# A change to a kernel

A Trainium2 kernel in raw Bass. Each change is traced through the code before it is run; then its result is given, and at the end why.

## The inputs

The reference program's inputs, by name, type and shape:

~~~text
L0_attn_x: float32 [4, 256, 512]
L0_attn_Wq: float32 [512, 512]
L0_attn_Wk: float32 [128, 512]
L0_attn_Wv: float32 [128, 512]
L0_attn_Wo: float32 [512, 512]
L0_ffn_W1: float32 [512, 2048]
L0_ffn_fc1_bias: float32 [2048]
L0_ffn_W2: float32 [2048, 512]
L0_ffn_fc2_bias: float32 [512]
L1_attn_w_qkv: float32 [768, 512]
L1_attn_b_qkv: float32 [768]
L1_attn_w_dense: float32 [512, 512]
L1_attn_b_dense: float32 [512]
L1_ffn_w12: float32 [1024, 512]
L1_ffn_b12: float32 [1024]
L1_ffn_w3: float32 [512, 512]
L1_ffn_b3: float32 [512]
~~~

## The kernel

This version passes the check below. Parts that the changes do not touch are left out, as marked.

~~~python
from contextlib import ExitStack
import numpy as np
import concourse.bass as bass
from concourse import mybir
F32 = mybir.dt.float32
F32R = mybir.dt.float32r
BF16 = mybir.dt.bfloat16
ALU = mybir.AluOpType
ACT = mybir.ActivationFunctionType
AX = mybir.AxisListType
P = 128
B, T, D = 4, 256, 512
HD = 16
NH, NKV = 32, 8
REP = NH // NKV
KT = D // P
QKV = (NH + 2 * NKV) * HD
S = 4
UH = NH // S
TT = T // P
NT = B * TT
HALF = B * T // 2
HT = HALF // P
ROWS = 96
MROW = 4 * HD
EPS = 1e-5
SCALES = (1.0 / 4.0, 1.0 / 16.0)
MASKED = -1e38
CHUNKS = (2048 // P, 512 // P)
ACC = (0, 1, 2, 6)
RAW = 3
BESIDE = 9
HID = (5, 4, 3, 7)
def parts(x):
    count = KT * (x[1] + 1) if x[0] == "up" else 4
    return [("part", x, p) for p in range(count - 1)] + [x]
def woven(main, side, ahead=0):
    o, done = [], 0
    for k, x in enumerate(main):
        o.append(x)
        want = len(side) * max(k + 1 - ahead, 0) // (len(main) - ahead)
        o += side[done:want]
        done = want
    return o
def attention_start(L):
    n0, u0 = B * L, B * S * L
    first = L == 0
    o = [("ln", n0), ("xn", n0, 0), ("xn", n0, 1), ("store_xn", n0)]
    if first:
        o += [("split", L, "attn", 2), ("stats", L, 1), ("split", L, "attn", 0), ("rstd", L, 1)]
    o += [("ln", n0 + 1)]
    for pair in (2, 0):
        o += parts(("qkv", n0, pair)) + [("store", n0, pair)]
    o += [("load_km", n0, 0), ("load_q", n0, 0), ("load_q", n0, 1)]
    if first:
        o += [("split", L, "attn", 1), ("stats", L, 2), ("rstd", L, 2)]
    o += parts(("qkv", n0, 1)) + [("store", n0, 1), ("load_ke", n0, 0)]
    if first:
        o += [("load_q", n0, 2), ("load_q", n0, 3), ("load_km", n0, 1), ("load_ke", n0, 1)]
    o += [("xn", n0 + 1, 0), ("xn", n0 + 1, 1), ("store_xn", n0 + 1), ("v", n0)]
    if first:
        o += [("stats", L, 3), ("rstd", L, 3)]
    for pair, u in ((0, u0), (1, u0 + 1)):
        proj = parts(("qkv", n0 + 1, pair)) + [("store", n0 + 1, pair)]
        ms = [("m", u, i) for i in range(8)]
        o += woven(ms, proj) if first else proj + ms
        if pair == 0:
            o += [("split", L, "attn", 3)] if first else [("load_km", n0, 1), ("load_ke", n0, 1)]
    k = o.index(("m", u0 + 1, 2))
    o = o[:k] + [("mt", u0), ("mrow", u0)] + o[k:]
    return o + ([("split", L, "attn", 4)] if first else [("load_q", n0, 2), ("load_q", n0, 3)])
def beside_units(n, L):
    b = n - B * L
    more = b < B - 1
    at = {(s, i): [] for s in range(S) for i in range(8)}
    def place(s, i, steps):
        for k, x in enumerate(steps):
            place_at = (s + (i + k) // 8, (i + k) % 8)
            at[place_at].append(x)
        return place_at
    def project(s, i, pair):
        end = place(s, i, parts(("qkv", n + 1, pair)))
        at[end].append(("store", n + 1, pair))
    if b > 0:
        place(0, 2, [("v", n)])
    if more:
        project(0, 2, 2)
        if b > 0:
            place(0, 0, parts(("qkv", n + 1, 0))[2:])
            at[0, 1].append(("store", n + 1, 0))
            project(2, 2, 1)
    if b > 0:
        place(0, 6, parts(("wo", n - 1, 0)))
        place(1, 1, parts(("wo", n - 1, 1)))
    if b + 2 < B:
        if L == 1:
            at[1, 5].append(("stats", L, b + 2))
            at[2, 0].append(("rstd", L, b + 2))
        at[2, 6].append(("ln", n + 2))
        at[3, 1].append(("xn", n + 2, 0))
        at[3, 4] += [("xn", n + 2, 1), ("store_xn", n + 2)]
        place(3, 6, parts(("qkv", n + 2, 0))[:2])
    if not more:
        at[2, 3].append(("split", L, "up", 0))
        at[2, 5].append(("split", L, "up", 1))
        at[2, 7].append(("split", L, "down", 0))
        place(3, 0, parts(("up", L, 0)))
        if L == 0:
            place(3, 4, parts(("up", L, 1)))
    return at
def attention_order(L):
    n0, u0, u1 = B * L, B * S * L, B * S * (L + 1)
    o = []
    for u in range(u0, u1):
        n, s = divmod(u, S)
        b = n - n0
        more = b < B - 1
        if s == 0:
            beside = beside_units(n, L)
        for i in range(8):
            if i == 0:
                if s == 0 and b > 0:
                    o += [("load_ke", n, 1), ("load_q", n, 3)]
                if s > 1 and more:
                    o += [("load_q", n + 1, s - 1)]
                if s == 2 and more:
                    o += [("load_km", n + 1, 1), ("load_ke", n + 1, 0)]
                if s > 0 and not more:
                    o += [("load_xf", L, s - 1)]
            o += [("st", u, i)]
            if u + 2 < u1:
                o += [("m", u + 2, i)]
            if i == 1 and u > u0:
                o += [("pv", u - 1, 1)]
            if i == 2 and u + 1 < u1:
                o += [("mt", u + 1), ("mrow", u + 1)]
            if i == 7 and s == 0 and more:
                o += [("load_km", n + 1, 0)]
            if i == 0 and s == 1 and more:
                o += [("load_q", n + 1, 0)]
            if i in (2, 3, 4, 5) and u > u0:
                o += [("norm", u - 1, i - 2)]
            if i == 5:
                o += [("pv", u, 0)]
            o += beside[s, i]
    o += [("load_xf", L, 3), ("pv", u1 - 1, 1)]
    o += [("norm", u1 - 1, k) for k in range(4)]
    o += [("hidden", L, 0), ("wo", n0 + B - 1, 0), ("wo", n0 + B - 1, 1)]
    return o + ([("up", L, 1)] if L == 1 else [])
def ffn_order(L):
    C = CHUNKS[L]
    first = 2 * C - BESIDE
    cut = L == 0
    o, late = [], []
    for c in range(2 * C + 1):
        part = []
# ... lines 157 to 164 left out
        if c >= 1:
# ... lines 166 to 168 left out
            if (c - 1) % C == C - 1:
                h = (c - 1) // C
                part += [("add", L, h)]
                if L == 1:
                    part += [("out", h)]
                elif h == 0:
                    part += [(kind, 1, b) for b in range(2) for kind in ("stats", "rstd")]
        if c + 1 < 2 * C:
            part += [("split", L, "down", c + 1)]
        if L == 0 and c % 4 == 2 and c < 20:
            part += [("split", 1, "attn", c // 4)]
        if cut:
            late += part
# ... lines 182 to 188 left out
def program_order():
    o = [("stats", 0, 0), ("rstd", 0, 0)] + attention_start(0)
    for L in range(2):
        o += attention_order(L) + ffn_order(L)
    return o
def work_banks(order, wk):
    bank, before, last, taken = {}, {}, {}, set()
    beside, recent = False, [3, 4, 5, 7]
    for step in order:
# ... lines 198 to 207 left out
            bank[x], before[x] = k, last.get(k)
            last[k] = x
            taken.add(k)
        if step in wk:
            taken.remove(bank[step])
            recent.remove(bank[step])
            recent.append(bank[step])
    return bank, before
def numbered(order, *kinds):
    return {x: k for k, x in enumerate(x for x in order if x[0] in kinds)}
def build(nc, x_in, attn_w, up_w, down_w, up_b, qkv_b, out_b, rope, out):
    order = program_order()
    wk = numbered(order, "m", "mt", "xn", "qkv", "v", "wo")
    cp = numbered(order, "xn", "qkv")
    sp = numbered(order, "split")
    stg = numbered(order, "store")
    stt = numbered(order, "stats")
    lns = numbered(order, "ln")
    ups = numbered(order, "up")
    downs = numbered(order, "down")
    adds = numbered(order, "add")
    bank_of, before = work_banks(order, wk)
# ... lines 230 to 237 left out
    hips = {x: k for k, x in enumerate(x for x in order if x[0] == "qkv" and x[1] >= B)}
    qscr = nc.dram_tensor("q_parts", (2 * B, S, 2 * HD, UH * T), F32, kind="Internal").ap()
    kscr = nc.dram_tensor("k_parts", (2 * B, 4, HD, NKV * T), F32, kind="Internal").ap()
    xscr = nc.dram_tensor("xn_parts", (2, 2, P, 2 * KT, HALF), F32, kind="Internal").ap()
    with ExitStack() as ctx:
        def sb(name, shape, dt=F32):
            return ctx.enter_context(nc.sbuf_tensor(name, shape, dt))
        def sem(name):
            return ctx.enter_context(nc.semaphore(name))
        banks = ctx.enter_context(nc.psum_tensor("banks", [P, 8, 512], F32))
# ... lines 248 to 253 left out
        xn = sb("xn", [P, TT, D])
# ... lines 255 to 272 left out
        table = sb("table", [P, 2, T])
        bias_qkv = sb("bias_qkv", [P, QKV // P])
        bias_up = sb("bias_up", [P, 24])
        bias_out = sb("bias_out", [P, 2, D], F32R)
        ones = sb("ones", [P, P], F32R)
        ident = sb("ident", [P, P])
        identb = sb("identb", [P, P], BF16)
# ... lines 280 to 287 left out
        rstd = sb("rstd", [P, NT])
# ... lines 289 to 291 left out
        bias_raw = probs[:, 0:2, :]
        hid_f = hid[:, 0]
        gate_f = hid[:, 1]
        x_loaded = [sem(f"x_loaded{b}") for b in range(B)]
        c_loaded = sem("c_loaded")
        made = sem("made")
        identb_made = sem("identb_made")
        bias_split = sem("bias_split")
        raw_loaded = [sem(f"raw_loaded{k}") for k in range(RAW)]
# ... lines 301 to 308 left out
        wk_emptied = sem("wk_emptied")
# ... lines 310 to 334 left out
        lo_done = sem("lo_done")
        bias_added = sem("bias_added")
        down_done = sem("down_done")
        added = sem("added")
        out_done = sem("out_done")
        def st_index(u, i):
            return 8 * u + i
        def unit(u):
            n, s = divmod(u, S)
            return n, s, s // 2
        def stores_in(layers, slot):
            return sum(k % 2 == slot for x, k in stg.items() if x[1] < B * layers)
        def work_bank(x):
            return bank_of[x]
        def last_fill(x, b):
            return [y for y in order[:order.index(x)] if bank_of.get(y) == b][-1]
        def stat_tiles(x):
            return range(TT * x[2], TT * x[2] + TT)
        def piece(L, what, k):
            if what == "attn":
                if k < 3:
                    to = [w_qkv[:, h, k, :, :] for h in range(2)]
                else:
                    to = [w_out[:, h, 2 * (k - 3):2 * (k - 3) + 2, :] for h in range(2)]
                return attn_w[L][:, k * 1024:(k + 1) * 1024], 1024, [y.rearrange("p k n -> p (k n)") for y in to]
            c = k % CHUNKS[L]
            if what == "up":
                n = 512 * (L + 1)
                return up_w[L][c], n, [w_up[:, k % 2, h, 0:n] for h in range(2)]
            return down_w[L][c], 512, [w_down[:, k % 2, h, :] for h in range(2)]
        def wait_weights_free(eng, L, what, k):
            if what == "attn" and L == 1:
                eng.wait_ge(wk_filled, wk[("wo", B - 1, 1)] + 1)
            if what == "up" and L == 1 and k < 2:
                eng.wait_ge(down_done, 2 * CHUNKS[0])
            if what == "up" and ups[("up", L, k)] >= 2:
                eng.wait_ge(up_done, ups[("up", L, k)] - 1)
            if what == "down" and downs[("down", L, k)] >= 2:
                eng.wait_ge(down_done, downs[("down", L, k)] - 1)
        IDENT, ZEROED, ONES_V, M_ROWS, ALL_MADE = 2, 3, 5, 6, 13
        block = ctx.enter_context(nc.Block())
        @block.sync
        def _(sp_):
            for b in range(B):
                if b == 2:
                    sp_.wait_ge(raw_loaded[2], 16)
                sp_.dma_start(x_res[:, TT * b:TT * b + TT, :],
                              x_in[b].rearrange("(t p) d -> p t d", p=P)).then_inc(x_loaded[b], 16)
            for dst, src in ((table[:, :, :], rope), (bias_qkv[:, :], qkv_b), (bias_up[:, :], up_b)):
                sp_.dma_start(dst, src).then_inc(c_loaded, 16)
            sp_.wait_ge(made, ZEROED)
            for row in (0, 32):
                sp_.dma_start(bias_raw[row:row + 2, :, :], out_b).then_inc(c_loaded, 16)
            for x in order:
                if x[0] == "store_xn":
                    n = x[1]
                    L, b = divmod(n, B)
                    sp_.wait_ge(wk_emptied, wk[("xn", n, 1)] + 1)
                    if n >= 1:
                        sp_.wait_ge(xn_stored, 16 * n)
                    sp_.dma_start(xscr[L, b // 2, :, :, (b % 2) * T:(b % 2) * T + T],
                                  xnT[:, :, :, :].rearrange("p h k t -> p (h k) t").bitcast(F32)).then_inc(xn_stored, 16)
                if x[0] == "store":
                    _, n, pair = x
                    k = stg[x]
                    if n < B:
                        sp_.wait_ge(wk_emptied, wk[("qkv", n, pair)] + 1)
                    else:
                        sp_.wait_ge(rot_lo, hips[("qkv", n, pair)] + 1)
                    if pair < 2:
                        for j in range(2):
                            dst = qscr[n, 2 * pair + j].rearrange("(h d) (g t) -> (d g) h t", h=2, g=UH)
                            sp_.dma_start(dst, stage[:, k % 2, :, j, :].bitcast(F32)).then_inc(staged[k % 2], 16)
                    else:
                        for j in range(2):
# ... lines 410 to 422 left out
                if x[0] in ("load_km", "load_ke"):
# ... lines 424 to 430 left out
                    elif n:
                        sp_.wait_ge(st_filled, st_index(S * (n - 1) + 2 * f + 1, 7) + 1)
                    sp_.dma_start(buf[0:4 * HD, 4 * f:4 * f + 4, :].rearrange("p g t -> p (g t)").bitcast(F32),
                                  kscr[n].rearrange("q d x -> (q d) x")[:, g]).then_inc(done, 16)
                if x[0] == "mrow":
                    u = x[1]
                    n, s, f = unit(u)
                    sp_.wait_ge(wk_emptied, wk[("mt", u)] + 1)
                    sp_.dma_start(big[MROW:MROW + 1, s, :, :].bitcast(F32),
                                  max_t[:, u % 2, :].bitcast(F32)).then_inc(m_loaded[s], 16)
                if x[0] == "load_xf":
                    _, L, e = x
                    h, part = divmod(e, 2)
                    sp_.wait_ge(xn_stored, 16 * B * (L + 1))
                    sp_.wait_ge(st_filled, st_index(S * (B * L + B - 1) + e, 7) + 1)
                    for rows in (slice(0, 64), slice(64, P)):
                        sp_.dma_start(big[rows, e, :, :].rearrange("p g t -> p (g t)").bitcast(F32),
# ... lines 448 to 458 left out
        def _(pool):
            def load(k, x):
                src, n, _ = piece(*x[1:])
                pool.dma_start(raw[:, k % RAW, 0:n], src).then_inc(raw_loaded[k % RAW], 16)
# ... lines 463 to 495 left out
            def in_order():
                pool.wait_ge(*last[0])
            for x in order:
# ... lines 499 to 509 left out
                if x[0] == "qkv" and x[1] >= B:
# ... lines 511 to 514 left out
                    if hips[x]:
                        pool.wait_ge(rot_done, hips[x])
                    in_order()
                    nc.gpsimd.tensor_tensor(rot_a[:, 0:w, :], qkv_v[:, 0:w, :],
                                            table[:, 0:1, :].to_broadcast([P, w, T]), ALU.mult).then_inc(rot_cos, 1)
                    last[0] = (rot_cos, hips[x] + 1)
                    pool.wait_ge(rot_hi, hips[x] + 1)
                    in_order()
                    nc.gpsimd.tensor_tensor(stage[:, k % 2, 1, 0:w, :], rot_b[:, 0:w, :],
                                            stage[:, k % 2, 0, 0:w, :].bitcast(F32), ALU.subtract).then_inc(rot_lo, 1)
                    last[0] = (rot_lo, hips[x] + 1)
        @block.tensor
        def _(pe):
            def work(x):
                k, y = bank_of[x], before[x]
                if y:
                    pe.wait_ge(wk_emptied, wk[y] + 1)
                if k == 7 and (not y or units_done[x] > units_done[y]):
                    pe.wait_ge(o_turned, units_done[x])
                if k in (4, 5) and y and hidden_done[x] > hidden_done[y]:
                    pe.wait_ge(lo_done, hidden_done[x])
                return k
            def three(out_ap, lhs, rhs, first, last, **kw):
                for j, (a, b_) in enumerate(((0, 0), (1, 0), (0, 1))):
                    mm = nc.tensor.matmul(out_ap, lhs(a), rhs(b_), start=first and j == 0, stop=last and j == 2, **kw)
                return mm
            pe.wait_ge(made, IDENT)
            for step in order:
# ... lines 543 to 547 left out
                def mine(groups):
                    w = len(groups) // count
                    return groups if part is None else groups[part * w:part * w + w]
                if x[0] == "xn":
# ... lines 552 to 554 left out
                    for c in range(KT):
                        mm = nc.tensor.transpose(banks[:, k, c * P:c * P + P], xn[:, t, c * P:c * P + P], ident[:, :])
                    mm.then_inc(wk_filled, 1)
                if x[0] == "qkv":
                    _, n, pair = x
                    k = work(x) if opens else work_bank(x)
                    if opens:
                        pe.wait_ge(wk_emptied, wk[("xn", n, 1)] + 1)
                        pe.wait_ge(lo_split, sp[("split", n // B, "attn", pair)] + 1)
                    for j, c in mine([(j, c) for j in range(2) for c in range(KT)]):
                        mm = three(banks[:, k, j * T:j * T + T],
                                   lambda h: w_qkv[:, h, pair, c, j * P:j * P + P], lambda h: xnT[:, h, c, :],
                                   c == 0, c == KT - 1)
                    if closes:
                        mm.then_inc(wk_filled, 1)
                if x[0] == "v":
                    n = x[1]
# ... lines 572 to 576 left out
                if x[0] == "m":
# ... lines 578 to 592 left out
                    if n >= B:
                        diagonal = banks[:, k, :].rearrange("p (r t) -> p r t", r=2)[:, :, t * P:t * P + P]
                        mm = nc.tensor.matmul(diagonal, identb[:, :], mask_qk[:, None, :].to_broadcast([P, 2, P]),
                                              start=False, stop=True, skip_group_check=True)
                    mm.then_inc(wk_filled, 1)
                if x[0] == "mt":
                    u = x[1]
                    n, s, f = unit(u)
                    k = work(x)
                    pe.wait_ge(wk_emptied, wk[("m", u, 7)] + 1)
                    for t in range(TT):
                        mm = nc.tensor.transpose(banks[0:UH, k, t * P:t * P + P], neg_max[:, s, t, :], ident[:, :])
                    mm.then_inc(wk_filled, 1)
                if x[0] == "st":
                    _, u, i = x
# ... lines 608 to 612 left out
                    if k == 0:
                        pe.wait_ge(made, ALL_MADE)
                    if x == ("st", B * S, 0):
                        pe.wait_ge(added, NT)
                    if i == 0:
                        pe.wait_ge(m_loaded[s], 16 * (n + 1))
                        pe.wait_ge(ke_loaded[f], 16 * (n + 1))
# ... lines 620 to 631 left out
                if x[0] == "pv":
# ... lines 633 to 637 left out
                    if x == ("pv", B * S, 0):
                        pe.wait_ge(added, NT)
                    if x == ("pv", B * S + 1, 0):
                        pe.wait_ge(wk_emptied, wk[last_fill(x, 7)] + 1)
                    if t == 0 and s == 0:
                        pe.wait_ge(wk_emptied, wk[("v", n)] + 1)
                    for g in range(4):
                        o = banks[32 * g:32 * g + 32, 6 + u % 2, :]
                        p_ = probs[:, 4 * t + g, :]
# ... lines 647 to 663 left out
                if x[0] == "up":
# ... lines 665 to 667 left out
                    if opens:
                        pe.wait_ge(lo_split, sp[("split", L, "up", c)] + 1)
                        if c % CHUNKS[L] == 0:
                            pe.wait_ge(xf_loaded[h], 64 * (L + 1))
                        if c < 2:
                            for k in hid_banks:
                                pe.wait_ge(wk_emptied, wk[last_fill(x, k)] + 1)
                            if 7 in hid_banks:
                                pe.wait_ge(o_turned, B * S * (L + 1))
                        else:
# ... lines 678 to 684 left out
                    if closes:
                        mm.then_inc(up_done, 1)
                if x[0] == "bias":
                    _, L, h = x
                    if h == 0:
                        pe.wait_ge(exp_done, 8 * B * S * (L + 1))
                        pe.wait_ge(o_turned, B * S * (L + 1))
                    else:
                        pe.wait_ge(added, 4 * (2 * L + h))
                    pe.wait_ge(bias_split, 1)
                    for t in range(HT):
                        nc.tensor.matmul(banks[:, ACC[t], :], ones[:, :], bias_out[:, L, :],
                                         start=True, stop=False, skip_group_check=True)
                if x[0] == "down":
                    _, L, c = x
                    if opens:
                        pe.wait_ge(lo_split, sp[("split", L, "down", c)] + 1)
                        pe.wait_ge(lo_done, downs[x] + 1)
                    for t in mine(range(HT)):
                        mm = three(banks[:, ACC[t], :], lambda h: hid_part[L][h][:, c % 2, t * P:t * P + P],
                                   lambda h: w_down[:, c % 2, h, :], False, c % CHUNKS[L] == CHUNKS[L] - 1,
                                   skip_group_check=True)
                    if closes:
                        mm.then_inc(down_done, 1)
        @block.scalar
        def _(act):
            copies = 0
            for x in order:
# ... lines 713 to 732 left out
                if x[0] == "qkv":
# ... lines 734 to 738 left out
                    if n < B:
                        if k >= 2:
                            act.wait_ge(staged[k % 2], 32 * (k // 2))
                        ins = nc.scalar.copy(stage[:, k % 2, 0, 0:w, :], bank[:, 0:w, :])
                    else:
                        if hips[x]:
                            act.wait_ge(rot_cos, hips[x])
                            act.wait_ge(wk_emptied, wk[next(y for y, k_ in hips.items() if k_ == hips[x] - 1)] + 1)
                        for j in range(w):
                            ins = nc.scalar.activation(qkv_v[:, j, :], bank[:, j, :], ACT.Identity,
                                                       bias=bias_qkv[:, 2 * pair + j:2 * pair + j + 1])
                    if pair == 2:
                        if n % B:
                            act.wait_ge(wk_filled, wk[("v", n - 1)] + 1)
                        elif n:
                            act.wait_ge(wk_filled, wk[("v", n - 1)] + 1)
                        if n < B:
                            ins = nc.scalar.copy(v_t[:, :], bank[:, 1, :])
                        else:
                            ins = nc.scalar.activation(v_t[:, :], bank[:, 1, :], ACT.Identity, bias=bias_qkv[:, 5:6])
                    ins.then_inc(wk_copied, 1)
                    if n >= B:
                        act.wait_ge(rot_done, hips[x] + 1)
                        act.wait_ge(staged[k % 2], 32 * (k // 2))
                        nc.scalar.copy(stage[:, k % 2, 0, 0:w, :], rot_b[:, 0:w, :]).then_inc(rot_hi, 1)
                if x[0] == "st":
# ... lines 765 to 785 left out
                if x[0] == "hidden":
                    _, L, c = x
                    k = ups[("up", L, c)]
                    hid_hi = hid_part[L][0]
                    act.wait_ge(up_done, k + 1)
                    act.wait_ge(c_loaded, 80)
                    cc = c % CHUNKS[L]
                    if c == 0:
                        act.wait_ge(pv_done, 2 * B * S * (L + 1) - 1)
                    if c == 0 and L == 1:
                        for e in range(2):
                            act.wait_ge(staged[e], 32 * stores_in(L + 1, e))
                    if L == 0:
                        bias = bias_up[:, cc:cc + 1]
# ... lines 800 to 814 left out
        def _(dve):
            steps = [0]
            def link(ins):
                steps[0] += 1
                ins.then_inc(stat_steps, 1)
                dve.wait_ge(stat_steps, steps[0])
            for x in order:
# ... lines 822 to 841 left out
                if x[0] == "rstd":
# ... lines 843 to 848 left out
                    link(nc.vector.tensor_tensor(rs1[:, t], rs1[:, t], var_e[:, t], ALU.mult))
                    link(nc.vector.tensor_scalar(rs1[:, t], rs1[:, t], -0.5, 1.5, ALU.mult, ALU.add))
                    link(nc.vector.tensor_tensor(rstd[:, t], rs0[:, t], rs1[:, t], ALU.mult))
                    if x == ("rstd", 0, B - 1):
                        nc.vector.tensor_copy(identb[:, :], ident[:, :]).then_inc(identb_made, 1)
                        dve.wait_ge(c_loaded, 80)
                        link(nc.vector.tensor_copy(bias_out[:, :, :], bias_raw[:, :, :]))
                        nc.vector.tensor_tensor(bias_out[32:64, :, :], bias_raw[32:64, :, :],
                                                bias_out[32:64, :, :].bitcast(F32), ALU.subtract).then_inc(bias_split, 1)
                if x[0] == "ln":
                    n = x[1]
                    for t in range(TT):
                        tile = TT * (n % B) + t
                        if n:
                            dve.wait_ge(wk_filled, wk[("xn", n - 1, t)] + 1)
                        nc.vector.tensor_scalar(xn[:, t, :], x_res[:, tile, :], mv[:, tile, 0:1], rstd[:, tile:tile + 1],
                                                ALU.subtract, ALU.mult).then_inc(ln_done, 1)
                if x[0] == "xn":
                    _, n, t = x
                    dve.wait_ge(wk_copied, cp[x] + 1)
                    nc.vector.tensor_tensor(xnT[:, 1, :, t * P:t * P + P],
                                            banks[:, work_bank(x), :].rearrange("p (k t) -> p k t", k=KT),
                                            xnT[:, 0, :, t * P:t * P + P].bitcast(F32), ALU.subtract).then_inc(wk_emptied, 1)
                if x[0] == "qkv":
                    _, n, pair = x
                    k = stg[("store", n, pair)]
                    w = 2 if pair < 2 else 1
                    dve.wait_ge(wk_copied, cp[x] + 1)
                    if n < B:
                        bank = banks[:, work_bank(x), :].rearrange("p (j t) -> p j t", j=2)
                        nc.vector.tensor_tensor(stage[:, k % 2, 1, 0:w, :], bank[:, 0:w, :],
                                                stage[:, k % 2, 0, 0:w, :].bitcast(F32), ALU.subtract).then_inc(wk_emptied, 1)
                    else:
                        if hips[x]:
                            dve.wait_ge(rot_lo, hips[x])
                        other = table[:, 1:2, :]
                        nc.vector.tensor_tensor(rot_b[0:64, 0:w, :], qkv_v[64:P, 0:w, :],
                                                other[64:P].to_broadcast([64, w, T]), ALU.mult).then_inc(rot_sin, 1)
                        nc.vector.tensor_tensor(rot_b[64:P, 0:w, :], qkv_v[0:64, 0:w, :],
                                                other[0:64].to_broadcast([64, w, T]), ALU.mult).then_inc(wk_emptied, 1)
                        dve.wait_ge(rot_sin, hips[x] + 1)
                        dve.wait_ge(wk_emptied, wk[x] + 1)
                        dve.wait_ge(rot_cos, hips[x] + 1)
                        nc.vector.tensor_tensor(rot_b[:, 0:w, :], rot_b[:, 0:w, :], rot_a[:, 0:w, :],
                                                ALU.add).then_inc(rot_done, 1)
                if x[0] == "v":
                    n = x[1]
                    dve.wait_ge(wk_filled, wk[x] + 1)
                    if n == 0:
                        dve.wait_ge(made, ONES_V)
                    if n:
                        dve.wait_ge(pv_done, 2 * S * n)
                    nc.vector.tensor_copy(v_sb[:, :, :, 0:HD],
                                          banks[:, work_bank(x), 0:TT * P].rearrange("p (t g d) -> p t g d", t=TT, g=NKV)
                                          ).then_inc(wk_emptied, 1)
                if x[0] == "m":
                    _, u, i = x
# ... lines 906 to 950 left out
                if x[0] == "hidden":
# ... lines 952 to 962 left out
                    if k >= 2:
                        dve.wait_ge(down_done, k - 1)
                    nc.vector.tensor_tensor(hid_lo[:, c % 2, :], hid_f[:, c % 2, :], hid_hi[:, c % 2, :].bitcast(F32),
                                            ALU.subtract).then_inc(lo_done, 1)
                if x[0] == "add":
                    _, L, h = x
                    dve.wait_ge(down_done, downs[("down", L, (h + 1) * CHUNKS[L] - 1)] + 1)
                    for t in range(HT):
                        nc.vector.tensor_tensor(x_res[:, HT * h + t, :], x_res[:, HT * h + t, :], banks[:, ACC[t], :],
                                                ALU.add).then_inc(added, 1)
_PERM_HEAD = [[4 * (4 * (s // 2) + g) + 2 * (s % 2) + r for g in range(4) for r in range(2)] for s in range(S)]
def _layouts(i):
    def q_rows(head_row):
        return np.array([head_row(_PERM_HEAD[s][h]) + d for s in range(S) for d in range(HD) for h in range(UH)])
    def kd(base):
        return np.array([base(g) + d for d in range(HD) for g in range(NKV)])
    def gd(base):
        return np.array([base(g) + d for g in range(NKV) for d in range(HD)])
    def by_part(w):
        return w.T.reshape(KT, P, -1).transpose(1, 0, 2)
# ... lines 983 to 990 left out
    attn = [np.concatenate([by_part(w).reshape(P, KT, 3, 2 * P).transpose(0, 2, 1, 3).reshape(P, -1),
                            o.reshape(P, -1)], 1) for w, o in zip((w0, w1), outs)]
# ... lines 993 to 996 left out
    up_b = np.concatenate([i["L0_ffn_fc1_bias"].reshape(-1, P), i["L1_ffn_b12"].reshape(-1, P)]).T
    zero = np.zeros(D, np.float32)
    out_b = np.stack([np.stack([i["L0_ffn_fc2_bias"], i["L1_ffn_b3"]]), np.stack([zero, i["L1_attn_b_dense"]])])
# ... lines 1000 to 1002 left out
    row = np.arange(P) // 8
    rope = np.stack([cos[row % 8], np.where((row < 8)[:, None], sin[row % 8], -sin[row % 8])], 1).astype(np.float32)
# ... lines 1005 to 1008 left out
def kernel(**inputs):
    import concourse.bacc as _bacc
    from concourse.bass_utils import run_bass_kernel_spmd as _run
    nc = _bacc.Bacc("TRN2", target_bir_lowering=False, num_devices=1)
    arrays = _layouts({k: np.asarray(v) for k, v in inputs.items()})
    a = {k: nc.dram_tensor(f"in_{k}", v.shape, F32, kind="ExternalInput").ap() for k, v in arrays.items()}
    out = nc.dram_tensor("out", (B, T, D), F32, kind="ExternalOutput").ap()
    build(nc, a["x"], [a["attn0"], a["attn1"]], [a["up0"], a["up1"]], [a["down0"], a["down1"]],
          a["up_b"], a["qkv_b"], a["out_b"], a["rope"], out)
    r = _run(nc, [{f"in_{k}": v for k, v in arrays.items()}], core_ids=[0])
    return r.results[0]["out"]
~~~

## The check

Each version is built for the chip and then run in the instruction-level simulator with its race detector on. The run must end, and the outputs must be finite and agree with the reference within bounds. A version can fail by a data race, a semaphore race, a deadlock, NaN or inf, wrong values, a read of memory that it has not written, or a refusal by the build. The simulator fills memory that was never written with NaN and refuses most reads of bytes that still belong to an earlier tile.

## Change 1, to the kernel above

~~~diff
--- before.py
+++ after.py
@@ -34,6 +34,11 @@
 def parts(x):
     count = KT * (x[1] + 1) if x[0] == "up" else 4
     return [("part", x, p) for p in range(count - 1)] + [x]
+def project(n, pair):
+    x = ("qkv", n, pair)
+    return parts(x) + [("drain", x)] + ([("round", x)] if n >= B else []) + [("store", n, pair)]
+def transposed(n):
+    return [("xn", n, 0), ("xn", n, 1), ("drain", ("xn", n, 0)), ("drain", ("xn", n, 1)), ("store_xn", n)]
 def woven(main, side, ahead=0):
     o, done = [], 0
     for k, x in enumerate(main):
@@ -45,23 +50,21 @@
 def attention_start(L):
     n0, u0 = B * L, B * S * L
     first = L == 0
-    o = [("ln", n0), ("xn", n0, 0), ("xn", n0, 1), ("store_xn", n0)]
+    o = [("ln", n0)] + transposed(n0)
     if first:
         o += [("split", L, "attn", 2), ("stats", L, 1), ("split", L, "attn", 0), ("rstd", L, 1)]
     o += [("ln", n0 + 1)]
     for pair in (2, 0):
-        o += parts(("qkv", n0, pair)) + [("store", n0, pair)]
+        o += project(n0, pair)
     o += [("load_km", n0, 0), ("load_q", n0, 0), ("load_q", n0, 1)]
     if first:
-        o += [("split", L, "attn", 1), ("stats", L, 2), ("rstd", L, 2)]
-    o += parts(("qkv", n0, 1)) + [("store", n0, 1), ("load_ke", n0, 0)]
+        o += [("split", L, "attn", 1)]
+    o += project(n0, 1) + [("load_ke", n0, 0)]
     if first:
         o += [("load_q", n0, 2), ("load_q", n0, 3), ("load_km", n0, 1), ("load_ke", n0, 1)]
-    o += [("xn", n0 + 1, 0), ("xn", n0 + 1, 1), ("store_xn", n0 + 1), ("v", n0)]
-    if first:
-        o += [("stats", L, 3), ("rstd", L, 3)]
+    o += transposed(n0 + 1) + [("v", n0)]
     for pair, u in ((0, u0), (1, u0 + 1)):
-        proj = parts(("qkv", n0 + 1, pair)) + [("store", n0 + 1, pair)]
+        proj = project(n0 + 1, pair)
         ms = [("m", u, i) for i in range(8)]
         o += woven(ms, proj) if first else proj + ms
         if pair == 0:
@@ -78,35 +81,27 @@
             place_at = (s + (i + k) // 8, (i + k) % 8)
             at[place_at].append(x)
         return place_at
-    def project(s, i, pair):
-        end = place(s, i, parts(("qkv", n + 1, pair)))
-        at[end].append(("store", n + 1, pair))
     if b > 0:
-        place(0, 2, [("v", n)])
+        place(0, 3, [("v", n)])
     if more:
-        project(0, 2, 2)
+        place(0, 2, project(n + 1, 2))
         if b > 0:
-            place(0, 0, parts(("qkv", n + 1, 0))[2:])
-            at[0, 1].append(("store", n + 1, 0))
-            project(2, 2, 1)
+            place(0, 0, project(n + 1, 0)[2:])
+            place(2, 2, project(n + 1, 1))
     if b > 0:
         place(0, 6, parts(("wo", n - 1, 0)))
         place(1, 1, parts(("wo", n - 1, 1)))
     if b + 2 < B:
-        if L == 1:
-            at[1, 5].append(("stats", L, b + 2))
-            at[2, 0].append(("rstd", L, b + 2))
+        at[1, 5].append(("stats", L, b + 2))
+        at[2, 0].append(("rstd", L, b + 2))
         at[2, 6].append(("ln", n + 2))
-        at[3, 1].append(("xn", n + 2, 0))
-        at[3, 4] += [("xn", n + 2, 1), ("store_xn", n + 2)]
+        place(3, 1, transposed(n + 2))
         place(3, 6, parts(("qkv", n + 2, 0))[:2])
     if not more:
         at[2, 3].append(("split", L, "up", 0))
         at[2, 5].append(("split", L, "up", 1))
         at[2, 7].append(("split", L, "down", 0))
-        place(3, 0, parts(("up", L, 0)))
-        if L == 0:
-            place(3, 4, parts(("up", L, 1)))
+        place(3, 0, parts(("up", L, 0))[:4])
     return at
 def attention_order(L):
     n0, u0, u1 = B * L, B * S * L, B * S * (L + 1)
@@ -143,7 +138,10 @@
             if i == 5:
                 o += [("pv", u, 0)]
             o += beside[s, i]
-    o += [("load_xf", L, 3), ("pv", u1 - 1, 1)]
+    rest = parts(("up", L, 0))[4:] if L == 1 else parts(("up", L, 1))
+    if L == 0:
+        o += rest[:1]
+    o += [("load_xf", L, 3), ("pv", u1 - 1, 1)] + rest[1 - L:]
     o += [("norm", u1 - 1, k) for k in range(4)]
     o += [("hidden", L, 0), ("wo", n0 + B - 1, 0), ("wo", n0 + B - 1, 1)]
     return o + ([("up", L, 1)] if L == 1 else [])
@@ -171,10 +169,10 @@
                 part += [("add", L, h)]
                 if L == 1:
                     part += [("out", h)]
-                elif h == 0:
-                    part += [(kind, 1, b) for b in range(2) for kind in ("stats", "rstd")]
         if c + 1 < 2 * C:
             part += [("split", L, "down", c + 1)]
+        if L == 0 and C < c < C + 5:
+            part += [(("stats", "rstd")[(c - C - 1) % 2], 1, (c - C - 1) // 2)]
         if L == 0 and c % 4 == 2 and c < 20:
             part += [("split", 1, "attn", c // 4)]
         if cut:
@@ -208,16 +206,19 @@
             bank[x], before[x] = k, last.get(k)
             last[k] = x
             taken.add(k)
-        if step in wk:
-            taken.remove(bank[step])
-            recent.remove(bank[step])
-            recent.append(bank[step])
+        if step[0] == "drain" or step in wk and step[0] not in ("xn", "qkv"):
+            x = step[1] if step[0] == "drain" else step
+            taken.remove(bank[x])
+            recent.remove(bank[x])
+            recent.append(bank[x])
     return bank, before
 def numbered(order, *kinds):
     return {x: k for k, x in enumerate(x for x in order if x[0] in kinds)}
 def build(nc, x_in, attn_w, up_w, down_w, up_b, qkv_b, out_b, rope, out):
     order = program_order()
     wk = numbered(order, "m", "mt", "xn", "qkv", "v", "wo")
+    em = {x: k for k, x in enumerate(x[1] if x[0] == "drain" else x for x in order
+                                     if x[0] in ("m", "mt", "v", "wo", "drain"))}
     cp = numbered(order, "xn", "qkv")
     sp = numbered(order, "split")
     stg = numbered(order, "store")
@@ -293,6 +294,7 @@
         hid_f = hid[:, 0]
         gate_f = hid[:, 1]
         x_loaded = [sem(f"x_loaded{b}") for b in range(B)]
+        bias_loaded = sem("bias_loaded")
         c_loaded = sem("c_loaded")
         made = sem("made")
         identb_made = sem("identb_made")
@@ -335,6 +337,7 @@
         lo_done = sem("lo_done")
         bias_added = sem("bias_added")
         down_done = sem("down_done")
+        acc_filled = sem("acc_filled")
         added = sem("added")
         out_done = sem("out_done")
         def st_index(u, i):
@@ -375,30 +378,33 @@
         block = ctx.enter_context(nc.Block())
         @block.sync
         def _(sp_):
-            for b in range(B):
-                if b == 2:
-                    sp_.wait_ge(raw_loaded[2], 16)
+            def load_x(b):
                 sp_.dma_start(x_res[:, TT * b:TT * b + TT, :],
                               x_in[b].rearrange("(t p) d -> p t d", p=P)).then_inc(x_loaded[b], 16)
-            for dst, src in ((table[:, :, :], rope), (bias_qkv[:, :], qkv_b), (bias_up[:, :], up_b)):
-                sp_.dma_start(dst, src).then_inc(c_loaded, 16)
+            load_x(0)
+            load_x(1)
             sp_.wait_ge(made, ZEROED)
             for row in (0, 32):
-                sp_.dma_start(bias_raw[row:row + 2, :, :], out_b).then_inc(c_loaded, 16)
+                sp_.dma_start(bias_raw[row:row + 2, :, :], out_b).then_inc(bias_loaded, 16)
             for x in order:
                 if x[0] == "store_xn":
                     n = x[1]
                     L, b = divmod(n, B)
-                    sp_.wait_ge(wk_emptied, wk[("xn", n, 1)] + 1)
+                    sp_.wait_ge(wk_emptied, em[("xn", n, 1)] + 1)
                     if n >= 1:
                         sp_.wait_ge(xn_stored, 16 * n)
                     sp_.dma_start(xscr[L, b // 2, :, :, (b % 2) * T:(b % 2) * T + T],
                                   xnT[:, :, :, :].rearrange("p h k t -> p (h k) t").bitcast(F32)).then_inc(xn_stored, 16)
+                    if n == 1:
+                        load_x(2)
+                        load_x(3)
+                        for dst, src in ((table[:, :, :], rope), (bias_qkv[:, :], qkv_b), (bias_up[:, :], up_b)):
+                            sp_.dma_start(dst, src).then_inc(c_loaded, 16)
                 if x[0] == "store":
                     _, n, pair = x
                     k = stg[x]
                     if n < B:
-                        sp_.wait_ge(wk_emptied, wk[("qkv", n, pair)] + 1)
+                        sp_.wait_ge(wk_emptied, em[("qkv", n, pair)] + 1)
                     else:
                         sp_.wait_ge(rot_lo, hips[("qkv", n, pair)] + 1)
                     if pair < 2:
@@ -435,7 +441,7 @@
                 if x[0] == "mrow":
                     u = x[1]
                     n, s, f = unit(u)
-                    sp_.wait_ge(wk_emptied, wk[("mt", u)] + 1)
+                    sp_.wait_ge(wk_emptied, em[("mt", u)] + 1)
                     sp_.dma_start(big[MROW:MROW + 1, s, :, :].bitcast(F32),
                                   max_t[:, u % 2, :].bitcast(F32)).then_inc(m_loaded[s], 16)
                 if x[0] == "load_xf":
@@ -518,6 +524,11 @@
                     nc.gpsimd.tensor_tensor(rot_a[:, 0:w, :], qkv_v[:, 0:w, :],
                                             table[:, 0:1, :].to_broadcast([P, w, T]), ALU.mult).then_inc(rot_cos, 1)
                     last[0] = (rot_cos, hips[x] + 1)
+                if x[0] == "round":
+                    x = x[1]
+                    _, n, pair = x
+                    w = 2 if pair < 2 else 1
+                    k = stg[("store", n, pair)]
                     pool.wait_ge(rot_hi, hips[x] + 1)
                     in_order()
                     nc.gpsimd.tensor_tensor(stage[:, k % 2, 1, 0:w, :], rot_b[:, 0:w, :],
@@ -528,7 +539,7 @@
             def work(x):
                 k, y = bank_of[x], before[x]
                 if y:
-                    pe.wait_ge(wk_emptied, wk[y] + 1)
+                    pe.wait_ge(wk_emptied, em[y] + 1)
                 if k == 7 and (not y or units_done[x] > units_done[y]):
                     pe.wait_ge(o_turned, units_done[x])
                 if k in (4, 5) and y and hidden_done[x] > hidden_done[y]:
@@ -559,7 +570,7 @@
                     _, n, pair = x
                     k = work(x) if opens else work_bank(x)
                     if opens:
-                        pe.wait_ge(wk_emptied, wk[("xn", n, 1)] + 1)
+                        pe.wait_ge(wk_emptied, em[("xn", n, 1)] + 1)
                         pe.wait_ge(lo_split, sp[("split", n // B, "attn", pair)] + 1)
                     for j, c in mine([(j, c) for j in range(2) for c in range(KT)]):
                         mm = three(banks[:, k, j * T:j * T + T],
@@ -599,7 +610,7 @@
                     u = x[1]
                     n, s, f = unit(u)
                     k = work(x)
-                    pe.wait_ge(wk_emptied, wk[("m", u, 7)] + 1)
+                    pe.wait_ge(wk_emptied, em[("m", u, 7)] + 1)
                     for t in range(TT):
                         mm = nc.tensor.transpose(banks[0:UH, k, t * P:t * P + P], neg_max[:, s, t, :], ident[:, :])
                     mm.then_inc(wk_filled, 1)
@@ -613,7 +624,7 @@
                     if k == 0:
                         pe.wait_ge(made, ALL_MADE)
                     if x == ("st", B * S, 0):
-                        pe.wait_ge(added, NT)
+                        pe.wait_ge(added, NT - 1)
                     if i == 0:
                         pe.wait_ge(m_loaded[s], 16 * (n + 1))
                         pe.wait_ge(ke_loaded[f], 16 * (n + 1))
@@ -638,9 +649,9 @@
                     if x == ("pv", B * S, 0):
                         pe.wait_ge(added, NT)
                     if x == ("pv", B * S + 1, 0):
-                        pe.wait_ge(wk_emptied, wk[last_fill(x, 7)] + 1)
+                        pe.wait_ge(wk_emptied, em[last_fill(x, 7)] + 1)
                     if t == 0 and s == 0:
-                        pe.wait_ge(wk_emptied, wk[("v", n)] + 1)
+                        pe.wait_ge(wk_emptied, em[("v", n)] + 1)
                     for g in range(4):
                         o = banks[32 * g:32 * g + 32, 6 + u % 2, :]
                         p_ = probs[:, 4 * t + g, :]
@@ -671,7 +682,7 @@
                             pe.wait_ge(xf_loaded[h], 64 * (L + 1))
                         if c < 2:
                             for k in hid_banks:
-                                pe.wait_ge(wk_emptied, wk[last_fill(x, k)] + 1)
+                                pe.wait_ge(wk_emptied, em[last_fill(x, k)] + 1)
                             if 7 in hid_banks:
                                 pe.wait_ge(o_turned, B * S * (L + 1))
                         else:
@@ -689,10 +700,10 @@
                     if h == 0:
                         pe.wait_ge(exp_done, 8 * B * S * (L + 1))
                         pe.wait_ge(o_turned, B * S * (L + 1))
-                    else:
-                        pe.wait_ge(added, 4 * (2 * L + h))
                     pe.wait_ge(bias_split, 1)
                     for t in range(HT):
+                        if h == 1:
+                            pe.wait_ge(added, HT * 2 * L + t + 1)
                         nc.tensor.matmul(banks[:, ACC[t], :], ones[:, :], bias_out[:, L, :],
                                          start=True, stop=False, skip_group_check=True)
                 if x[0] == "down":
@@ -704,6 +715,8 @@
                         mm = three(banks[:, ACC[t], :], lambda h: hid_part[L][h][:, c % 2, t * P:t * P + P],
                                    lambda h: w_down[:, c % 2, h, :], False, c % CHUNKS[L] == CHUNKS[L] - 1,
                                    skip_group_check=True)
+                        if c % CHUNKS[L] == CHUNKS[L] - 1 and t < HT - 1:
+                            mm.then_inc(acc_filled, 1)
                     if closes:
                         mm.then_inc(down_done, 1)
         @block.scalar
@@ -743,7 +756,7 @@
                     else:
                         if hips[x]:
                             act.wait_ge(rot_cos, hips[x])
-                            act.wait_ge(wk_emptied, wk[next(y for y, k_ in hips.items() if k_ == hips[x] - 1)] + 1)
+                            act.wait_ge(wk_emptied, em[next(y for y, k_ in hips.items() if k_ == hips[x] - 1)] + 1)
                         for j in range(w):
                             ins = nc.scalar.activation(qkv_v[:, j, :], bank[:, j, :], ACT.Identity,
                                                        bias=bias_qkv[:, 2 * pair + j:2 * pair + j + 1])
@@ -757,7 +770,11 @@
                         else:
                             ins = nc.scalar.activation(v_t[:, :], bank[:, 1, :], ACT.Identity, bias=bias_qkv[:, 5:6])
                     ins.then_inc(wk_copied, 1)
-                    if n >= B:
+                if x[0] == "round":
+                        x = x[1]
+                        _, n, pair = x
+                        k = stg[("store", n, pair)]
+                        w = 2 if pair < 2 else 1
                         act.wait_ge(rot_done, hips[x] + 1)
                         act.wait_ge(staged[k % 2], 32 * (k // 2))
                         nc.scalar.copy(stage[:, k % 2, 0, 0:w, :], rot_b[:, 0:w, :]).then_inc(rot_hi, 1)
@@ -788,7 +805,7 @@
                     k = ups[("up", L, c)]
                     hid_hi = hid_part[L][0]
                     act.wait_ge(up_done, k + 1)
-                    act.wait_ge(c_loaded, 80)
+                    act.wait_ge(c_loaded, 48)
                     cc = c % CHUNKS[L]
                     if c == 0:
                         act.wait_ge(pv_done, 2 * B * S * (L + 1) - 1)
@@ -849,12 +866,6 @@
                     link(nc.vector.tensor_tensor(rs1[:, t], rs1[:, t], var_e[:, t], ALU.mult))
                     link(nc.vector.tensor_scalar(rs1[:, t], rs1[:, t], -0.5, 1.5, ALU.mult, ALU.add))
                     link(nc.vector.tensor_tensor(rstd[:, t], rs0[:, t], rs1[:, t], ALU.mult))
-                    if x == ("rstd", 0, B - 1):
-                        nc.vector.tensor_copy(identb[:, :], ident[:, :]).then_inc(identb_made, 1)
-                        dve.wait_ge(c_loaded, 80)
-                        link(nc.vector.tensor_copy(bias_out[:, :, :], bias_raw[:, :, :]))
-                        nc.vector.tensor_tensor(bias_out[32:64, :, :], bias_raw[32:64, :, :],
-                                                bias_out[32:64, :, :].bitcast(F32), ALU.subtract).then_inc(bias_split, 1)
                 if x[0] == "ln":
                     n = x[1]
                     for t in range(TT):
@@ -863,13 +874,15 @@
                             dve.wait_ge(wk_filled, wk[("xn", n - 1, t)] + 1)
                         nc.vector.tensor_scalar(xn[:, t, :], x_res[:, tile, :], mv[:, tile, 0:1], rstd[:, tile:tile + 1],
                                                 ALU.subtract, ALU.mult).then_inc(ln_done, 1)
-                if x[0] == "xn":
+                if x[0] == "drain" and x[1][0] == "xn":
+                    x = x[1]
                     _, n, t = x
                     dve.wait_ge(wk_copied, cp[x] + 1)
                     nc.vector.tensor_tensor(xnT[:, 1, :, t * P:t * P + P],
                                             banks[:, work_bank(x), :].rearrange("p (k t) -> p k t", k=KT),
                                             xnT[:, 0, :, t * P:t * P + P].bitcast(F32), ALU.subtract).then_inc(wk_emptied, 1)
-                if x[0] == "qkv":
+                if x[0] == "drain" and x[1][0] == "qkv":
+                    x = x[1]
                     _, n, pair = x
                     k = stg[("store", n, pair)]
                     w = 2 if pair < 2 else 1
@@ -879,6 +892,7 @@
                         nc.vector.tensor_tensor(stage[:, k % 2, 1, 0:w, :], bank[:, 0:w, :],
                                                 stage[:, k % 2, 0, 0:w, :].bitcast(F32), ALU.subtract).then_inc(wk_emptied, 1)
                     else:
+                        dve.wait_ge(c_loaded, 48)
                         if hips[x]:
                             dve.wait_ge(rot_lo, hips[x])
                         other = table[:, 1:2, :]
@@ -887,7 +901,7 @@
                         nc.vector.tensor_tensor(rot_b[64:P, 0:w, :], qkv_v[0:64, 0:w, :],
                                                 other[0:64].to_broadcast([64, w, T]), ALU.mult).then_inc(wk_emptied, 1)
                         dve.wait_ge(rot_sin, hips[x] + 1)
-                        dve.wait_ge(wk_emptied, wk[x] + 1)
+                        dve.wait_ge(wk_emptied, em[x] + 1)
                         dve.wait_ge(rot_cos, hips[x] + 1)
                         nc.vector.tensor_tensor(rot_b[:, 0:w, :], rot_b[:, 0:w, :], rot_a[:, 0:w, :],
                                                 ALU.add).then_inc(rot_done, 1)
@@ -895,6 +909,11 @@
                     n = x[1]
                     dve.wait_ge(wk_filled, wk[x] + 1)
                     if n == 0:
+                        nc.vector.tensor_copy(identb[:, :], ident[:, :]).then_inc(identb_made, 1)
+                        dve.wait_ge(bias_loaded, 32)
+                        link(nc.vector.tensor_copy(bias_out[:, :, :], bias_raw[:, :, :]))
+                        nc.vector.tensor_tensor(bias_out[32:64, :, :], bias_raw[32:64, :, :],
+                                                bias_out[32:64, :, :].bitcast(F32), ALU.subtract).then_inc(bias_split, 1)
                         dve.wait_ge(made, ONES_V)
                     if n:
                         dve.wait_ge(pv_done, 2 * S * n)
@@ -966,8 +985,11 @@
                                             ALU.subtract).then_inc(lo_done, 1)
                 if x[0] == "add":
                     _, L, h = x
-                    dve.wait_ge(down_done, downs[("down", L, (h + 1) * CHUNKS[L] - 1)] + 1)
                     for t in range(HT):
+                        if t < HT - 1:
+                            dve.wait_ge(acc_filled, (HT - 1) * adds[x] + t + 1)
+                        else:
+                            dve.wait_ge(down_done, downs[("down", L, (h + 1) * CHUNKS[L] - 1)] + 1)
                         nc.vector.tensor_tensor(x_res[:, HT * h + t, :], x_res[:, HT * h + t, :], banks[:, ACC[t], :],
                                                 ALU.add).then_inc(added, 1)
 _PERM_HEAD = [[4 * (4 * (s // 2) + g) + 2 * (s % 2) + r for g in range(4) for r in range(2)] for s in range(S)]
~~~

### Trace

1. Diff hunks, in order.
 - `project(n, pair)` returns the parts, the qkv step, a `drain`, a `round` when n >= B, then `store`. `transposed(n)` does the same for xn.
 - `attention_start` uses both, and drops stats/rstd of batches 2 and 3.
 - `beside_units`: `place(0, 2, project(n + 1, 2))`, `place(0, 0, project(n + 1, 0)[2:])`, `place(2, 2, project(n + 1, 1))`; v moves to (0, 3); L0 stats/rstd for b+2; `up` is cut to four parts.
 - `attention_order` appends the remaining `up` parts; `ffn_order` spreads the L1 stats.
 - `work_banks` frees xn/qkv banks at the drain; `em` numbers `wk_emptied`.
 - `bias_loaded` is new, `c_loaded` falls to 48, and x loads 2 and 3 follow `store_xn` 1.
 - Pool and ScalarE gain `round`; DVE gains `drain`; identb and bias_out move to v(0).
 - `acc_filled` gates the adds; the waits of `bias` and `st` on `added` become finer.

2. `em` against its increments. DVE raises `wk_emptied` once in each of drain-xn, drain-qkv (in L1 on the second rot_b multiply; the first raises `rot_sin`) and v. m, mt and wo keep their own. `em` enumerates exactly those kinds in order, so `em[x] + 1` is the right value in the changed waits. Waits in left-out lines cannot be judged.

3. Biases. SP waits `made` >= 3, then posts two DMAs of 16 on `bias_loaded`; DVE waits 32 at v(0) before reading `bias_raw`. Could exp overwrite `probs` first? The first exp follows st(0,0), which needs `m_loaded`, then the mt drain, which DVE performs after v(0). Ordered.

4. `c_loaded`. Three DMAs give 48. ScalarE waits 48 at hidden(0,0), ahead of any L1 qkv bias read. DVE waits 48 in its L1 drain. Pool's first table read comes in L1; whether it waits on `wk_copied`, which would carry ScalarE's wait to it, lies in left-out lines. No visible wait asks for 80 any more.

5. Accumulators. HT = 4, NT = 8. PE posts `acc_filled` for t = 0, 1, 2, three per add; DVE waits 3*adds[x] + t + 1, that is 1, 2, 3 then 4, 5, 6. t = 3 uses `down_done`. Bias for h = 1 in L0 waits `added` 1..4, in L1 9..12, matching 8 adds in L0 plus t + 1. For `("st", B * S, 0)` the count 7 leaves only ACC[3] = bank 6 unread; pv(16,0), whose bank is 6 + 16 % 2 = 6, still waits 8. The st bank choice is left out, so that part rests on unseen lines.

6. `round`. Pool writes rot_a after `rot_done` of the previous qkv; DVE writes rot_b after the previous `rot_lo`; ScalarE copies after `rot_done` and `staged`; Pool subtracts after `rot_hi`. Buffers are protected for consecutive projections.

7. v and v_t. v(n) now sits at (0, 3) and qkv(n+1, 2) closes at (0, 5), so v_t is still read first. pv(u,0) is at i = 5, after v. The pv(u-1,1) steps that v's DVE wait counts are at i = 1. Closed.

8. Placement of stores against loads on SP. Is each store still ahead of the load that reads its scratch? `place` puts element k at (s + (i + k)//8, (i + k) % 8). For L = 0, n = 0, b = 0, `more` true, `project(1, 2)` has six elements: three parts, qkv, drain, store. From (0, 2) they land at:
 - parts at (0,2), (0,3), (0,4)
 - `("qkv", 1, 2)` at (0,5)
 - drain at (0,6)
 - `("store", 1, 2)` at (0,7)

 Formerly `at[end].append(("store", n + 1, pair))` put the store at (0,5).

9. The reader is in `attention_order`: `if i == 7 and s == 0 and more: o += [("load_km", n + 1, 0)]`. That line stands above `o += beside[s, i]` in the same trip. At u = 0, i = 7 the order therefore contains `("load_km", 1, 0)` and afterwards `("store", 1, 2)`. Does an earlier store(1, 2) exist? `attention_start(0)` stores pairs 2, 0, 1 of n = 0 and pairs 0, 1 of n = 1. Pair 2 of n = 1 appears only here.

10. Do they touch the same bytes? `load_km` runs `sp_.dma_start(buf[...], kscr[n]...)`, reading kscr[1]. The pair-2 arm of `store` is left out, but pairs 0 and 1 go to qscr and pair 2 holds keys (bank half 0) with v_t from half 1; no other step can supply kscr. So load_km(1, 0) needs store(1, 2).

11. Both are issued by SP in one `for x in order` loop. The load must be held for the store's completion, since the Trainium skill's DMA page says DMAs are not ordered by queue and a dependent DMA must wait for the first one's completion semaphore. The store increments `staged[k % 2]`. The wait expression lies in left-out lines; if it targets this store's count, SP stops on a value that only its own next store can supply. A different queue for that load is excluded by the printed SP line. Without such a wait, the load would instead read unwritten kscr[1]; the passing version had to order this dependency, so the first reading is much more likely.

12. Can something else raise `staged` meanwhile? Only `store` DMAs do, all issued by SP, which is stopped. In the printed order, `("load_ke", 1, 0)` and all later loads are behind it on SP, so u = 4 finds no keys in `big`, PE waits on `ke_loaded`/`m_loaded`, and every engine runs dry.

13. The same slip elsewhere. In L1 a projection has seven elements: store(n+1, 2) lands at (1,0), behind load_km at (0,7). For b > 0, `place(2, 2, project(n + 1, 1))` puts store(n+1, 1) at (3,0), while `("load_q", n + 1, 2)` is added at the head of (3,0); it reads qscr[n+1, 2], written by pair 1. In L0 that store is at (2,7), in time. store(n+1, 0) lands at (0,3) or (0,4), before load_q(n+1, 0) at (1,0), in time.

14. Weighing. Counts, banks and accumulator waits hold on the printed lines. The step order does not: load_km(1, 0) is issued on SP ahead of the store that fills kscr[1], on every schedule and already in layer 0. The forecast is that SP waits for its own later store and the run hangs; an unwritten read is the lesser alternative, should the hidden wait not cover that store.

Verdict before the run: it deadlocks (chance of passing: 4 in 100).

### Result

The version deadlocked.

~~~text
DeadlockException: Deadlock detected!
simulate(): machine quiescent with 5 timeline(s) still parked — deadlock:
  Core 0: SP waits for an instruction of its own.
  Core 0: SP is stuck at I-107 (EventSemaphore, just before kernel.py:439): staged1 (Sem123) is 64 and must be >= 96. SP I-110 (DMACopy, kernel.py:417) would add 16, but comes 2 instructions after this wait, on the same engine; 19 more instructions would add to it.
  Core 0: ACT is stuck at I-5394 (EventSemaphore, just before kernel.py:794): st_filled (Sem136) is 16 and must be >= 17. PE I-1236 (Matmult, kernel.py:634) would add 1, but comes 1 instruction after I-1235, where PE is stuck; 239 more instructions would add to it.
  Core 0: PL is stuck at I-537 (EventSemaphore, just before kernel.py:513): ctx_hi (Sem143) is 1 and must be >= 2. ACT I-5412 (TensorCopy, kernel.py:802) would add 1, but comes 12 instructions after I-5394, where ACT is stuck; 30 more instructions would add to it.
  Core 0: PE is stuck at I-1235 (EventSemaphore, just before kernel.py:634): m_loaded2 (Sem134) is 0 and must be >= 16. SP I-117 (DMACopy, kernel.py:445) would add 16, but comes 7 instructions after I-107, where SP is stuck; 7 more instructions would add to it.
  Core 0: DVE is stuck at I-7028 (EventSemaphore, just before kernel.py:931): wk_filled (Sem118) is 46 and must be >= 47. PE I-1241 (Matmult, kernel.py:601) would add 1, but comes 4 instructions after I-1235, where PE is stuck; 305 more instructions would add to it.
~~~

## Trying a fix

Steps 8 to 11 found it: SP waits for staged1 >= 96 at 64, and its own later DMA at line 417 belongs to store(1, 2), number 5. Step 13 found the layer 1 twin, store(n+1, 1). Loads must follow their stores; both are mended.

~~~diff
--- before.py
+++ after.py
@@ -88,5 +88,5 @@
         if b > 0:
             place(0, 0, project(n + 1, 0)[2:])
-            place(2, 2, project(n + 1, 1))
+            place(2, 1, project(n + 1, 1))
     if b > 0:
         place(0, 6, parts(("wo", n - 1, 0)))
@@ -130,5 +130,5 @@
             if i == 2 and u + 1 < u1:
                 o += [("mt", u + 1), ("mrow", u + 1)]
-            if i == 7 and s == 0 and more:
+            if i == 1 and s == 1 and more:
                 o += [("load_km", n + 1, 0)]
             if i == 0 and s == 1 and more:
~~~

The key store sits at (0,7) or (1,0), so load_km at (1,1) follows it and still precedes its first reader, the m step at (2,0). Starting pair 1 at (2,1) puts its store no later than (2,7), ahead of load_q at (3,0). The shifted bank choice and the left-out load waits are the risk, as is a second fault behind the early stop; each visible wait points back in the order. Chance of passing: 80 in 100.

The patched version passed the check.

The run confirms that the hang is gone and that nothing behind it fails; the patched version was not run on a chip. The patch cures the order and drops no wait. It gives up the earlier place of `load_km` at (0,7), and moves the pair-1 projection in layer 0 too, where its store was in time. Neither hunk was run alone. `("load_q", n + 1, 2)` could instead have moved behind its store.

## Why change 1 failed

A queue cannot pass a wait that only its own later instruction satisfies: this follows from the code and the message. Before the change the store sat at (0,5), two slots ahead of the load line at i == 7, so the load's wait came behind the store that satisfies it. The Trainium skill's page on debugging hangs lists unsatisfiable semaphore waits as a hang cause, so a chip would hang too (not run).

The trace in hindsight. Steps 8 and 9 decided it. Step 12 is false in "u = 4 finds no keys in `big`": PE stops earlier, at unit 2, because `("mrow", 2)` sits behind the stuck SP wait. Steps 10 and 11 rested on the left-out store arm and load wait; the semaphore that SP names settles that the wait covers this store. Step 13's layer 1 placements recount correctly: the pair-1 store at (3,0) behind its `load_q` is a second ordering fault, not reached in the failing run, and the patched version removes it. The `load_q` arm is left out and no run had the second hunk alone, so this second fault rests on the placements and on the reading that `load_q` depends on that store. Doubts about unseen lines in steps 2, 4 and 5 raised no failure in the patched version, as far as this check sees.

To carry over. When a change lengthens a step list that is spread over slots, recompute the slot of its last store for each layer, and compare it, including the append order inside one slot, with every load or other step on the same queue that waits for that store.
